# A change to a kernel

A Trainium2 kernel in Tile for eight cores. Each change is traced through the code before it is run; then its result is given, and at the end why.

## The inputs

From the reference program:

~~~python
kernel_name = 'mk_decoder_postln_d1_seqx_r4_1db7b8'
~~~

The reference program's inputs, by name, type and shape, before any split over the cores:

~~~text
x: bfloat16 [8, 512, 256]
ctx_1024: bfloat16 [8, 512, 256]
L0_attn_Wq: bfloat16 [256, 256]
L0_attn_Wkv: bfloat16 [256, 512]
L0_attn_q_g: bfloat16 [16]
L0_attn_q_b: bfloat16 [16]
L0_attn_k_g: bfloat16 [16]
L0_attn_k_b: bfloat16 [16]
L0_attn_Wwin: bfloat16 [256, 32]
L0_attn_bwin: bfloat16 [32]
L0_attn_Wout: bfloat16 [256, 256]
L0_ffn_router_w: bfloat16 [8, 256]
L0_ffn_expert_w1: bfloat16 [8, 1024, 256]
L0_ffn_expert_w2: bfloat16 [8, 256, 1024]
~~~

## The kernel

This version passes the check below.

~~~python
import concourse.bass as bass
import concourse.tile as tile
from concourse import mybir
from concourse.libnrt import PhysicalAddress, get_dma_mask_from_physical, logical_to_physical_core_id
F32 = mybir.dt.float32
BF = mybir.dt.bfloat16
AF = mybir.ActivationFunctionType
OP = mybir.AluOpType
AX = mybir.AxisListType
CORES = ("core_a", "core_b", "hbm")
NW = 17
KB = 48
EPS = 1e-5
def input_shard_spec():
    return {"x": (CORES, None, None), "ctx_1024": (CORES, None, None)}
def kernel(tc, ins, outs):
    nc = tc.nc
    ins = {k: (v[:] if len(v.shape) == 1 else v[:, :] if len(v.shape) == 2 else v[:, :, :]) for k, v in ins.items()}
    x = ins["x"].flatten_outer_dims()
    ctx = ins["ctx_1024"].flatten_outer_dims()
    out = outs[0][:, :, :]
    V, S, G, T, SY = nc.vector, nc.scalar, nc.gpsimd, nc.tensor, nc.sync
    with tc.sbuf_pool(name="cst", bufs=1) as C, \
         tc.sbuf_pool(name="wk", bufs=2) as W, \
         tc.psum_pool(name="ps", bufs=1) as PS, \
         tc.tile_pool(name="dr", bufs=1, space=bass.MemoryType.DRAM) as DR:
        class Banks:
            def __init__(self, banks):
                self.use(banks)
            def use(self, banks):
                self.banks, self.n = banks, 0
            def __call__(self, dt=F32):
                b = self.banks[self.n % len(self.banks)]
                self.n += 1
                return PS.tile([128, 512] if dt == F32 else [128, 1024], dt, tag=f"b{b}", name=f"b{b}")
        ps = Banks(list(range(8)))
        class Pinned:
            def __init__(self, engine):
                self.engine = engine
            def __getattr__(self, name):
                call = getattr(self.engine, name)
                def pinned(*a, **k):
                    r = call(*a, **k)
                    return tc.keep_in_program_order(r) if isinstance(r, bass.BassInstruction) else r
                return pinned
        V, S, T, SY = Pinned(nc.vector), Pinned(nc.scalar), Pinned(nc.tensor), Pinned(nc.sync)
        xT = C.tile([128, 2, 512], BF, name="xT")
        SY.dma_start(out=xT[:], in_=x[:, :], transpose=True)
        wkv = C.tile([128, 2, 512], BF, name="wkv")
        nc.scalar.dma_start(out=wkv[:], in_=ins["L0_attn_Wkv"].rearrange("(k p) n -> p k n", p=128))
        wwin = C.tile([128, 2, 32], BF, name="wwin")
        nc.scalar.dma_start(out=wwin[:], in_=ins["L0_attn_Wwin"].rearrange("(k p) n -> p k n", p=128))
        bwin = C.tile([1, 32], BF, name="bwin")
        nc.scalar.dma_start(out=bwin[:], in_=ins["L0_attn_bwin"].unsqueeze(0))
        wq = C.tile([128, 2, 256], BF, name="wq")
        SY.dma_start(out=wq[:], in_=ins["L0_attn_Wq"].rearrange("(k p) n -> p k n", p=128))
        gb4 = C.tile([16, 4], BF, name="gb4")
        with nc.allow_non_contiguous_dma(reason="four 16-vectors"):
            for i, nm in enumerate(["k_g", "k_b", "q_g", "q_b"]):
                SY.dma_start(out=gb4[:, i:i + 1], in_=ins["L0_attn_" + nm].unsqueeze(1))
        ident = C.tile([128, 128], BF, name="ident")
        V.memset(ident[:], 1.0)
        G.affine_select(ident[:], ident[:], pattern=[[-1, 128]], compare_op=OP.is_equal, fill=0.0, base=0, channel_multiplier=1)
        every = C.tile([128, 8, 4, 256], BF, name="every")
        flat = every[:].rearrange("p r t n -> p (r t n)")
        vr = flat[:, 0:2176].rearrange("p (b n) -> p b n", b=16)
        z = flat[:, 2176:3328].bitcast(F32).rearrange("p (t w h) -> p t w h", t=4, w=9)
        neg = flat[:, 3328:4096]
        lnc = flat[:, 4096:5120].bitcast(F32)
        rsc = flat[:, 5120:5632]
        ones = C.tile([128, 128], BF, name="ones")
        V.memset(ones[:], 1.0)
        busy = Banks([7])()
        for _ in range(32):
            T.matmul(busy[:, 0:128], ones[:], ones[:], start=True, stop=True)
        V.memset(neg, -1e9)
        bm = C.tile([128, 8, 16], BF, name="bm")
        V.memset(bm[:], 1.0 / 16)
        G.affine_select(bm[:], bm[:], pattern=[[-16, 8], [0, 16]], compare_op=OP.is_ge, fill=0.0, base=0, channel_multiplier=1)
        G.affine_select(bm[:], bm[:], pattern=[[16, 8], [0, 16]], compare_op=OP.is_ge, fill=0.0, base=15, channel_multiplier=-1)
        bmf = bm[:].rearrange("p a b -> p (a b)")
        cm = C.tile([128, 128], BF, name="cm")
        V.tensor_sub(cm[:], ident[:], bmf)
        epsc = C.tile([128, 1], F32, name="epsc")
        V.memset(epsc[:], EPS)
        nhalf = C.tile([128, 1], F32, name="nhalf")
        V.memset(nhalf[:], -0.5)
        rr = C.tile([128, 9], F32, name="rr")
        G.iota(rr[:], pattern=[[1, 9]], base=0, channel_multiplier=0, allow_small_or_imprecise_dtypes=True)
        bmc = C.tile([128, 32], BF, name="bmc")
        V.memset(bmc[:], 0.0)
        V.tensor_copy(bmc[:, 0:8], bm[:, :, 0])
        ex = C.tile([128, 4, 128], BF, name="ex")
        for n in range(4):
            V.tensor_copy(ex[:, n].rearrange("p (a b) -> p a b", a=8), ident[:, 32 * n:32 * n + 8].unsqueeze(2).broadcast_to([128, 8, 16]))
        hm = C.tile([128, 4], F32, name="hm")
        V.tensor_add(hm[:], bm[:, 0:4, 0], bm[:, 4:8, 0])
        V.tensor_scalar(hm[:], hm[:], 16.0, None, OP.mult)
        rep = C.tile([16, 8, 16], BF, name="rep")
        V.tensor_copy(rep[:], ident[0:16, 0:16].unsqueeze(1).broadcast_to([16, 8, 16]))
        zr = C.tile([8, 16, 17], BF, name="zr")
        V.memset(zr[:], 0.0)
        V.memset(zr[:, :, 16], 1.0)
        km = C.tile([128, 2, 4, 528], BF, name="km")
        V.memset(km[:, :, :, 0:8], 0.0)
        V.memset(km[:, :, :, 520:528], 0.0)
        vs = C.tile([128, 4, 2, 8, 17], BF, name="vs")
        V.memset(vs[:, :, :, :, 16], 1.0)
        eb = C.tile([128, 4, 16, 64], BF, name="eb")
        (G.memset(eb[:].rearrange("p a b c -> p (a b c)").bitcast(F32), 0.0))
        tiny = C.tile([128, 1], F32, name="tiny")
        S.activation(tiny[:], ones[:, 0:1], AF.Silu)
        pd = DR.tile([512, KB * 16], BF, name="pd")
        vd = DR.tile([528, 272], BF, name="vd")
        for t in range(4):
            S.dma_start(out=pd[t * 128:(t + 1) * 128, :], in_=neg)
        SY.dma_start(out=vd[0:8, :], in_=zr[:].rearrange("p h d -> p (h d)"))
        SY.dma_start(out=vd[520:528, :], in_=zr[:].rearrange("p h d -> p (h d)"))
        ctxT = C.tile([128, 2, 512], BF, name="ctxT")
        SY.dma_start(out=ctxT[:], in_=ctx[:, :], transpose=True)
        xtok = C.tile([128, 4, 256], BF, name="xtok")
        SY.dma_start(out=xtok[:], in_=x.rearrange("(t p) n -> p t n", p=128))
        ctok = C.tile([128, 4, 256], BF, name="ctok")
        SY.dma_start(out=ctok[:], in_=ctx.rearrange("(t p) n -> p t n", p=128))
        wout = C.tile([128, 2, 256], BF, name="wout")
        SY.dma_start(out=wout[:], in_=ins["L0_attn_Wout"].rearrange("(k p) n -> p k n", p=128))
        rw8 = C.tile([8, 256], BF, name="rw8")
        SY.dma_start(out=rw8[:], in_=ins["L0_ffn_router_w"])
        qn = C.tile([128, 2, 512], BF, name="qn")
        hbuf = C.tile([128, 2, 8, 256], BF, name="hbuf")
        hb2 = hbuf[:].rearrange("p a b c -> p a (b c)")
        cen, tm = [hb2[:, i].rearrange("p (n s) -> p n s", n=4) for i in range(2)]
        sqs = {}
        def project(i, c):
            wt = (wkv, wq)[i]
            p = ps()
            for k in range(2):
                T.matmul(p[:], wt[:, k, c * 128: (c + 1) * 128], xT[:, k, :], start=(k == 0), stop=(k == 1))
            s_ = W.tile([128, 512], BF, tag="silu", name="silu", bufs=4)
            S.activation(s_[:], p[:], AF.Silu)
            return s_
        def center(n, s_):
            pc = ps()
            T.matmul(pc[:], cm[:], s_[:], start=True, stop=True)
            if n < 2:
                V.tensor_copy(cen[:, n], pc[:])
            else:
                S.activation(cen[:, n], pc[:], AF.Copy)
            sq = W.tile([128, 512], BF, tag="sq", name="sq", bufs=4)
            V.tensor_tensor(sq[:], cen[:, n], cen[:, n], OP.mult)
            sqs[n] = sq
        sk = [project(0, c) for c in range(2)]
        pw = ps()
        for t in range(4):
            for k in range(2):
                T.matmul(pw[:, t * 32:(t + 1) * 32], xT[:, k, t * 128:(t + 1) * 128], wwin[:, k, :], start=(k == 0), stop=False)
            T.matmul(pw[:, t * 32:(t + 1) * 32], ones[0:1, :], bwin[:], start=False, stop=True)
        wp = C.tile([128, 4, 32], F32, name="wp")
        S.activation(wp[:], pw[:, 0:128].rearrange("p (t n) -> p t n", t=4), AF.Silu)
        sq_ = [project(1, c) for c in range(2)]
        th = C.tile([128, 4, 32], F32, name="th")
        S.activation(th[:], wp[:], AF.Tanh, scale=0.5)
        center(0, sk[0])
        wid = C.tile([128, 4, 16], F32, name="wid")
        V.tensor_scalar(wid[:], th[:, :, 0:16], 4.0, 4.5, OP.mult, OP.add)
        shp = C.tile([128, 4, 16], F32, name="shp")
        V.tensor_scalar(shp[:], th[:, :, 16:32], 4.75, 5.25, OP.mult, OP.add)
        pen = C.tile([128, 4, NW, 16], BF, name="pen")
        pb = C.tile([128, 4, KB, 16], BF, name="pb")
        def slopes(t):
            zt = z[:, t:t + 2]
            V.tensor_tensor(zt, wid[:, t:t + 2].unsqueeze(2).broadcast_to([128, 2, 9, 16]),
                            rr[:].unsqueeze(1).unsqueeze(3).broadcast_to([128, 2, 9, 16]), OP.subtract)
            V.tensor_tensor(zt, zt, shp[:, t:t + 2].unsqueeze(2).broadcast_to([128, 2, 9, 16]), OP.mult)
        def penalties(t):
            V.tensor_scalar(pen[:, t:t + 2, 8:17], z[:, t:t + 2], -1.0, 5000.0, OP.add, OP.mult)
            V.tensor_copy(pen[:, t:t + 2, 0:8], pen[:, t:t + 2, 16:8:-1])
            for u in (t, t + 1):
                dst = bass.AP(pd.tensor, pd.offset + u * 128 * KB * 16, [[32 * KB * 16, 4], [(KB + 1) * 16, 32], [1, NW * 16]])
                SY.dma_start(out=dst, in_=pen[:, u].rearrange("p w h -> p (w h)"))
        def band(t):
            SY.dma_start(out=pb[:, t:t + 2].rearrange("p t k h -> p t (k h)"), in_=pd[t * 128:(t + 2) * 128, :].rearrange("(t p) n -> p t n", p=128))
        slopes(0)
        center(1, sk[1])
        center(2, sq_[0])
        S.activation(z[:, 0:2], z[:, 0:2], AF.Tanh, scale=0.5)
        center(3, sq_[1])
        penalties(0)
        slopes(2)
        for t in range(0, 4, 2):
            p = ps()
            for j in range(2):
                for k in range(2):
                    T.matmul(p[:, j * 256:(j + 1) * 256], xT[:, k, (t + j) * 128:(t + j + 1) * 128], wkv[:, k, 256:512], start=(k == 0), stop=(k == 1))
            for j in range(2):
                S.activation(vs[:, t + j, :, :, 0:16].rearrange("p i j d -> p j i d"),
                             p[:, j * 256:(j + 1) * 256].rearrange("p (j i d) -> p j i d", j=8, i=2), AF.Silu)
        SY.dma_start(out=vd[8:520, :].rearrange("(t p) n -> p t n", p=128), in_=vs[:].rearrange("p t i j d -> p t (i j d)"))
        band(0)
        for i in range(2):
            vsrc = bass.AP(vd.tensor, vd.offset + 136 * i, [[272, KB], [32 * 272, 16], [1, 136]])
            SY.dma_start(out=vr[64 * i:64 * i + KB], in_=vsrc)
        gbf = C.tile([128, 4], F32, name="gbf")
        pg = ps()
        T.matmul(pg[:, 0:4], rep[:].rearrange("p a b -> p (a b)"), gb4[:], start=True, stop=True)
        V.tensor_scalar(gbf[:, 2:4], pg[:, 2:4], 0.25, None, OP.mult)
        V.tensor_copy(gbf[:, 0:2], pg[:, 0:2])
        bh = C.tile([128, 4], F32, name="bh")
        V.tensor_scalar(bh[:], hm[:], gbf[:, 1:2], None, OP.mult)
        pv = ps()
        for n in range(4):
            T.matmul(pv[32 * n:32 * n + 32, :], bmc[:], sqs[n][:], start=True, stop=True)
        S.activation(lnc, pv[:], AF.Ln, bias=epsc[:])
        def ranged(lo, hi, banks):
            w = hi - lo
            ps = Banks(banks)
            S.activation(rsc[:, lo:hi], lnc[:, lo:hi], AF.Exp, scale=-0.5)
            for c in range(2):
                pr = ps()
                for i in range(2):
                    n = 2 * i + c
                    T.matmul(pr[:, i * w:(i + 1) * w], ex[:, n, :], rsc[:, lo:hi], start=True, stop=True)
                for i in range(2):
                    n = 2 * i + c
                    V.scalar_tensor_tensor(tm[:, n, lo:hi], pr[:, i * w:(i + 1) * w], gbf[:, 2 * i:2 * i + 1], cen[:, n, lo:hi], OP.mult, OP.mult)
                for v in (2, 3, 0, 1):
                    if v == 2 or (v == 1 and lo == 0):
                        S.activation(km[:, c, v, 8 + lo:8 + hi], tm[:, c, lo:hi], AF.Identity, bias=bh[:, v:v + 1], scale=hm[:, v:v + 1])
                    else:
                        (G if v == 3 else V).tensor_scalar(km[:, c, v, 8 + lo:8 + hi], tm[:, c, lo:hi], gbf[:, 1:2], hm[:, v:v + 1], OP.add, OP.mult)
                V.tensor_scalar(qn[:, c, lo:hi], tm[:, 2 + c, lo:hi], gbf[:, 3:4], None, OP.add)
        ranged(0, 144, [5, 6])
        S.activation(z[:, 2:4], z[:, 2:4], AF.Tanh, scale=0.5)
        penalties(2)
        band(2)
        V, S, T, SY = nc.vector, nc.scalar, nc.tensor, nc.sync
        w1T = C.tile([128, 8, 2, 1024], BF, name="w1T")
        w2T = C.tile([128, 8, 8, 256], BF, name="w2T")
        for e in range(8):
            for dst, nm in ((w1T, "w1"), (w2T, "w2")):
                d = SY.dma_start(out=dst[:, e], in_=ins["L0_ffn_expert_" + nm][e], transpose=True)
                tc.keep_in_program_order(d)
        cneg = C.tile([128, 128], BF, name="cneg")
        G.memset(cneg[:], 0.0)
        G.affine_select(cneg[:], cneg[:], pattern=[[-1, 128]], compare_op=OP.is_ge, fill=-1e10, base=0, channel_multiplier=1)
        rw = C.tile([128, 2, 8], F32, name="rw")
        rwm = C.tile([8, 1], F32, name="rwm")
        V.tensor_reduce(rwm[:], rw8[:], AX.X, OP.add)
        V.tensor_scalar(rwm[:], rwm[:], 1.0 / 256, None, OP.mult)
        rwc = C.tile([8, 256], F32, name="rwc")
        V.tensor_scalar(rwc[:], rw8[:], rwm[:], None, OP.subtract)
        identf = C.tile([128, 128], F32, name="identf")
        G.tensor_copy(identf[:], ident[:])
        prw = ps()
        for k in range(2):
            T.transpose(prw[:, k * 8:(k + 1) * 8], rwc[:, k * 128:(k + 1) * 128], identf[0:8, 0:8])
        V.tensor_copy(rw[:], prw[:, 0:16].rearrange("p (k e) -> p k e", k=2))
        mean = C.tile([128, 128], BF, name="mean")
        G.memset(mean[:], 1.0 / 256)
        pm = ps()
        for k in range(2):
            T.matmul(pm[:], mean[:], ctxT[:, k, :], start=(k == 0), stop=(k == 1))
        for k in range(2):
            V.tensor_tensor(ctxT[:, k], ctxT[:, k], pm[:], OP.subtract)
        tri = C.tile([128, 128], BF, name="tri")
        G.memset(tri[:], 1.0)
        G.affine_select(tri[:], tri[:], pattern=[[1, 128]], compare_op=OP.is_ge, fill=0.0, base=0, channel_multiplier=-1)
        io = C.tile([128, 256], BF, name="io")
        G.iota(io[:], pattern=[[1, 256]], base=1, channel_multiplier=0, allow_small_or_imprecise_dtypes=True)
        tw = C.tile([128, 4, 8, 2], BF, name="tw")
        for j in range(2):
            G.iota(tw[:, j::2, :, 0], pattern=[[0, 2], [0, 8]], base=128 * j + 1, channel_multiplier=1, allow_small_or_imprecise_dtypes=True)
        Mk = C.tile([128, 4, 8], BF, name="Mk")
        x2h = C.tile([128, 4, 256], BF, name="x2h")
        x2l = C.tile([128, 4, 256], BF, name="x2l")
        ybuf = C.tile([128, 2, 2, 256], BF, name="ybuf")
        yT = C.tile([128, 2, 2, 256], BF, name="yT")
        G.memset(yT[:].rearrange("p a b c -> p (a b c)").bitcast(F32), 0.0)
        G.memset(ybuf[:].rearrange("p a b c -> p (a b c)").bitcast(F32), 0.0)
        mine = C.tile([128, 4, 256], BF, name="mine")
        def ln_stats(src):
            st = W.tile([128, 6], F32, tag="bst", name="bst", bufs=4)
            mv = W.tile([128, 2], F32, tag="bmv", name="bmv", bufs=4)
            V.bn_stats(st[:], src)
            V.bn_aggr(mv[:], st[:])
            r = W.tile([128, 1], F32, tag="r2", name="r2", bufs=4)
            V.tensor_scalar(r[:], mv[:, 1:2], EPS, None, OP.add)
            G.tensor_tensor(r[:], r[:], nhalf[:], OP.pow)
            return mv, r
        def norm(dst, src, mv, r, eng=V):
            eng.tensor_scalar(dst, src, mv[:, 0:1], r[:], OP.subtract, OP.mult)
        def transpose2(ps, dst, src, dt=BF):
            p = ps(dt=dt)
            for k in range(2):
                T.transpose(p[:, k * 128:(k + 1) * 128], src[:, k * 128:(k + 1) * 128], (ident if dt == BF else identf)[:])
            S.activation(dst, p[:, 0:256].rearrange("p (k n) -> p k n", k=2), AF.Copy)
        busy = Banks([7])()
        def warm(*srcs):
            for src in srcs:
                T.matmul(busy[:, 0:src.shape[-1]], ident[:], src, start=True, stop=True)
        def attn(t):
            ps = Banks([2 * t, 2 * t + 1] if t < 2 else [4, 5]) if t < 3 else Banks([6, 5])
            E = eb[:, t].rearrange("p (c g j) k -> p g c j k", c=2, g=2)
            pbt = pb[:, t].rearrange("p k (c g j) -> p g c j k", c=2, g=2)
            mx = W.tile([128, 2, 8], BF, tag="mx", name="mx", bufs=4)
            scs = []
            for g in range(2):
                sc = ps()
                scs.append(sc)
                T.matmul(sc[:, 0:384].rearrange("p (c j k) -> p c j k", c=2, j=4), ident[:], pbt[:, g], start=True, stop=True)
                for c in range(2):
                    for b in range(4):
                        o = t * 128 + b * 32
                        T.matmul(sc[b * 32:(b + 1) * 32, c * 192:(c + 1) * 192].rearrange("p (j k) -> p j k", j=4),
                                 qn[64 * g:64 * g + 64, c, o:o + 32], km[64 * g:64 * g + 64, c, :, o:o + KB],
                                 start=False, stop=True, skip_group_check=True)
            for g in range(2):
                s3 = scs[g][:, 0:384].rearrange("p (h k) -> p h k", k=KB)
                V.tensor_reduce(mx[:, g], s3, AX.X, OP.max, negate=True)
                T.matmul(scs[g][:, 0:384], ident[:], mx[:, g].unsqueeze(2).broadcast_to([128, 8, KB]),
                         start=False, stop=True, skip_group_check=True)
                for c in range(2):
                    S.activation(E[:, g, c, :, 0:KB], scs[g][:, c * 192:(c + 1) * 192].rearrange("p (j k) -> p j k", j=4), AF.Exp)
                yield
            E = eb[:, t]
            pt = ps(dt=BF)
            at = W.tile([128, 8, 128], BF, tag="at", name="at", bufs=3)
            for u in range(2):
                for j in range(4 * u, 4 * u + 4):
                    T.transpose(pt[:, j * 128:(j + 1) * 128], E[:, 2 * j:2 * j + 2, :].rearrange("p a k -> p (a k)"), ident[:])
            for u in range(2):
                S.activation(at[:, 4 * u:4 * u + 4], pt[:, u * 512:u * 512 + 512].rearrange("p (j n) -> p j n", j=4), AF.Copy)
            warm(*[E[:, 8 * u:8 * u + 8, :].rearrange("p a k -> p (a k)") for u in range(2)])
            yield
            pos = [ps(), ps()]
            for j in range(8):
                for i in range(2):
                    for b in range(4):
                        T.matmul(pos[i][b * 32:(b + 1) * 32, j * 17:(j + 1) * 17], at[64 * i:64 * i + KB, j, b * 32:(b + 1) * 32],
                                 vr[64 * i:64 * i + KB, 4 * t + b, j * 17:(j + 1) * 17], start=True, stop=True)
            yield
            warm(at[:, 0:4].rearrange("p j n -> p (j n)"))
            ri = W.tile([128, 2, 8], F32, tag="ri", name="ri", bufs=4)
            ob = W.tile([128, 8, 2, 16], BF, tag="ob", name="ob", bufs=4)
            for i in range(2):
                po3 = pos[i][:, 0:136].rearrange("p (h d) -> p h d", d=17)
                V.reciprocal(ri[:, i], po3[:, :, 16])
                V.tensor_tensor(ob[:, :, i], po3[:, :, 0:16], ri[:, i].unsqueeze(2).broadcast_to([128, 8, 16]), OP.mult)
            yield
            oT = W.tile([128, 2, 128], BF, tag="oT", name="oT", bufs=4)
            transpose2(ps, oT[:], ob[:].rearrange("p j i d -> p (j i d)"))
            pz = ps()
            for c in range(2):
                T.matmul(pz[:, 0:256], oT[:, c, :], wout[:, c, :], start=(c == 0), stop=(c == 1))
            yield
            tz = W.tile([128, 256], F32, tag="tz", name="tz", bufs=2)
            S.activation(tz, pz[:, 0:256], AF.Tanh, scale=0.5)
            V.scalar_tensor_tensor(tz, tz, 1.0, pz[:, 0:256], OP.add, OP.mult)
            y1 = W.tile([128, 256], F32, tag="y1", name="y1", bufs=3)
            V.scalar_tensor_tensor(y1[:], tz, 0.5, xtok[:, t, :], OP.mult, OP.add)
            yield
            y1b = W.tile([128, 256], BF, tag="y1b", name="y1b", bufs=4)
            S.activation(y1b[:], y1[:], AF.Copy)
            y1T = W.tile([128, 2, 128], BF, tag="y1T", name="y1T", bufs=4)
            transpose2(ps, y1T[:], y1b[:])
            warm(y1b[:], y1b[:])
            mv, r = ln_stats(y1[:])
            yield
            n = (t + 1) * 128
            pq = ps()
            for k in range(2):
                T.matmul(pq[:, 0:n], y1T[:, k, :], ctxT[:, k, 0:n], start=(k == 0), stop=False)
            T.matmul(pq[:, n - 128:n], ident[:], cneg[:], start=False, stop=True)
            warm(y1T[:].rearrange("p k n -> p (k n)"))
            ss = W.tile([128, 1], F32, tag="ss", name="ss", bufs=4)
            m = W.tile([128, 1], F32, tag="m", name="m", bufs=4)
            V.tensor_reduce(m[:], pq[:, 0:n], AX.X, OP.max, negate=True)
            r16 = W.tile([128, 1], F32, tag="r16", name="r16", bufs=4)
            V.tensor_scalar(r16[:], r[:], 1.0 / 16, None, OP.mult)
            V.tensor_tensor(m[:], m[:], r16[:], OP.mult)
            yield
            P = W.tile([128, 512], BF, tag="P", name="P", bufs=3)
            S.activation(P[:, 0:n], pq[:, 0:n], AF.Exp, bias=m[:], scale=r16[:], accum_out=ss[:])
            x1 = W.tile([128, 256], F32, tag="x1", name="x1", bufs=4)
            nb = W.tile([128, 1], F32, tag="nb", name="nb", bufs=4)
            V.scalar_tensor_tensor(nb[:], mv[:, 0:1], -1.0, r[:], OP.mult, OP.mult)
            S.activation(x1[:], y1[:], AF.Identity, bias=nb[:], scale=r[:])
            yield
            pt = ps(dt=BF)
            for i in range(t + 1):
                T.transpose(pt[:, i * 128:(i + 1) * 128], P[:, i * 128:(i + 1) * 128], ident[:])
            PT = W.tile([128, 512], BF, tag="PT", name="PT", bufs=2)
            S.activation(PT[:, 0:n], pt[:, 0:n], AF.Copy)
            warm(P[:, 0:n])
            passed.add(t)
            if len(passed) == 4:
                S.activation(W.tile([128, 1], BF, tag="gl", name="gl")[:], PT[:, n - 1:n], AF.Gelu)
            pa = ps()
            for i in range(t + 1):
                T.matmul(pa[:, 0:256], PT[:, i * 128:(i + 1) * 128], ctok[:, i, :], start=(i == 0), stop=(i == t))
            yield
            y2 = W.tile([128, 256], F32, tag="y2", name="y2", bufs=2)
            V.reciprocal(ss[:], ss[:])
            V.scalar_tensor_tensor(y2[:], pa[:, 0:256], ss[:], x1[:], OP.mult, OP.add)
            yield
            y2T = W.tile([128, 2, 128], F32, tag="y2T", name="y2T", bufs=2)
            transpose2(ps, y2T[:], y2[:], F32)
            mv, r = ln_stats(y2[:])
            yield
            pr_ = ps()
            for k in range(2):
                T.matmul(pr_[:, 0:8], y2T[:, k, :], rw[:, k, :], start=(k == 0), stop=(k == 1))
            rs_ = W.tile([128, 8], F32, tag="rs_", name="rs_", bufs=4)
            V.tensor_copy(rs_[:], pr_[:, 0:8])
            m8 = W.tile([128, 8], F32, tag="m8", name="m8", bufs=4)
            V.max(m8[:], rs_[:])
            V.tensor_scalar(Mk[:, t], rs_[:], m8[:, 1:2], None, OP.is_ge)
            routed.add(t)
            dd = W.tile([128, 1], F32, tag="dd", name="dd", bufs=4)
            V.tensor_sub(dd[:], m8[:, 1:2], m8[:, 0:1])
            V.tensor_tensor(dd[:], dd[:], r[:], OP.mult)
            x2 = W.tile([128, 256], F32, tag="x2", name="x2", bufs=3)
            if t < 2:
                norm(x2[:], y2[:], mv, r)
            else:
                nb = W.tile([128, 1], F32, tag="nb2", name="nb2", bufs=2)
                V.scalar_tensor_tensor(nb[:], mv[:, 0:1], -1.0, r[:], OP.mult, OP.mult)
                S.activation(x2[:], y2[:], AF.Identity, bias=nb[:], scale=r[:])
            S.activation(x2h[:, t], x2[:], AF.Copy)
            G.tensor_tensor(x2l[:, t], x2[:], x2h[:, t], OP.subtract)
            S.activation(dd[:], dd[:], AF.Tanh, scale=0.5)
            yield
            e1 = W.tile([128, 8], F32, tag="e1", name="e1", bufs=4)
            E = V if t < 2 else G
            E.tensor_scalar(e1[:], rs_[:], m8[:, 0:1], None, OP.is_equal)
            wb = W.tile([128, 1], F32, tag="wb", name="wb", bufs=4)
            E.tensor_scalar(wb[:], dd[:], 0.5, 0.5, OP.mult, OP.add)
            E.tensor_scalar(e1[:], e1[:], dd[:], None, OP.mult)
            if t < 2:
                V.scalar_tensor_tensor(tw[:, t, :, 1], Mk[:, t], wb[:], e1[:], OP.mult, OP.subtract)
            else:
                mw = W.tile([128, 8], F32, tag="mw", name="mw", bufs=2)
                G.tensor_scalar(mw[:], Mk[:, t], wb[:], None, OP.mult)
                G.tensor_tensor(tw[:, t, :, 1], mw[:], e1[:], OP.subtract)
            yield
        I32 = mybir.dt.int32
        ET = mybir.EngineType
        shc = C.tile([1, 4], I32, name="shc")
        for i, c in enumerate((1, 2, 128, 256)):
            G.memset(shc[:, i:i + 1], c)
        eps = Banks([0, 1, 2])
        Rs, pouts, xss, PTs = {}, {}, {}, {}
        opened = []
        def phases(i):
            ps = eps
            h, e = divmod(i, 8)
            rn = T.shape_register(16 * h + e)
            P = W.tile([128, 2, 256], BF, tag="Pe", name="Pe", bufs=3)
            for j in range(2):
                V.tensor_scalar(P[:, j, :], io[:], Rs[h][:, j, e:e + 1], None, OP.is_equal)
            yield
            px = ps()
            for k in range(2):
                for j in range(2):
                    T.matmul(px[:, k * 256:(k + 1) * 256].shape_from_register(rn), x2h[:, 2 * h + j, k * 128:(k + 1) * 128],
                             P[:, j, :].shape_from_register(rn), start=(j == 0), stop=(j == 1))
            pi = ps()
            for c in range(2):
                for j in range(2):
                    T.matmul(pi[:, 2 * c:2 * c + 2], P[:, j, c * 128:(c + 1) * 128], tw[:, 2 * h + j, e, :], start=(j == 0), stop=(j == 1))
            yield
            xs = W.tile([128, 2, 256], BF, tag="xs", name="xs", bufs=3)
            rv = V.shape_register(8 * h + e)
            V.tensor_copy(xs[:].shape_from_register(rv), px[:].rearrange("p (k n) -> p k n", k=2).shape_from_register(rv))
            inf = W.tile([128, 4], F32, tag="inf", name="inf", bufs=3)
            V.tensor_copy(inf[:], pi[:, 0:4])
            xss[i] = xs
            yield
            PT = W.tile([128, 2, 256], BF, tag="PT8", name="PT8", bufs=5)
            for c in range(2):
                (G if c and h and i not in (11, 12) else V).tensor_scalar(PT[:, c], io[:], inf[:, 2 * c:2 * c + 1], inf[:, 2 * c + 1:2 * c + 2], OP.is_equal, OP.mult)
            PTs[i] = PT
        def lists(h):
            t0, ps = 2 * h, eps
            pr = ps()
            for j in range(2):
                T.matmul(pr[0:1, 16:24], ones[:, 0:1], Mk[:, t0 + j], start=(j == 0), stop=(j == 1))
            for j in range(2):
                T.matmul(pr[:, j * 8:(j + 1) * 8], tri[:], Mk[:, t0 + j], start=True, stop=(j == 0))
                if j:
                    T.matmul(pr[:, 8:16], ones[:], Mk[:, t0], start=False, stop=True)
            yield
            cf = W.tile([1, 16], F32, tag="cf", name="cf")
            V.tensor_scalar(cf[:, 8:16], pr[0:1, 16:24], 128.0, 127.0, OP.is_gt, OP.mult)
            ci = W.tile([1, 20], I32, tag="ci", name="ci")
            V.tensor_copy(ci[:, 16:20], shc[:])
            V.tensor_scalar(ci[:, 0:8], pr[0:1, 16:24], 1.0, None, OP.max)
            V.tensor_scalar(ci[:, 8:16], cf[:, 8:16], 1.0, None, OP.add)
            R = W.tile([128, 2, 8], F32, tag="R", name="R", bufs=2)
            V.tensor_tensor(R[:], pr[:, 0:16].rearrange("p (t e) -> p t e", t=2), Mk[:, t0:t0 + 2], OP.mult)
            Rs[h] = R
            if h:
                yield
            else:
                opened.append(phases(0))
                next(opened[0])
            _, cnt = nc.values_load_multi_w_load_instructions(ci[:, :], engines=(ET.PE, ET.Activation, ET.DVE), min_val=1, max_val=256,
                                                              skip_runtime_bounds_check_because="the counts are clamped to 1..256")
            one, two, c128, c256 = cnt[16:20]
            for e in range(0, 8, 4):
                T.move_shape([T.shape_register(16 * h + e + i) for i in range(4)], [[(one, cnt[e + i])] for i in range(4)])
            for e in range(0, 8, 4):
                T.move_shape([T.shape_register(16 * h + 8 + e + i) for i in range(4)], [[(one, cnt[8 + e + i])] for i in range(4)])
            for e in range(0, 8, 4):
                S.move_shape([S.shape_register(16 * h + e + i) for i in range(4)], [[(one, cnt[e + i]), (c256, two)] for i in range(4)])
            for e in range(0, 8, 4):
                S.move_shape([S.shape_register(16 * h + 8 + e + i) for i in range(4)], [[(one, cnt[8 + e + i]), (c128, two)] for i in range(4)])
            yield
            if not h:
                next(opened[0])
            for e in range(0, 8, 4):
                V.move_shape([V.shape_register(8 * h + e + i) for i in range(4)], [[(one, cnt[e + i]), (c256, two)] for i in range(4)])
            yield
        def accumulator(h):
            t0 = 2 * h
            pout = Banks([3 + 4 * h])()
            pouts[h] = pout[:].rearrange("p (t n) -> p t n", t=2)
            for i, part in enumerate((x2h, x2l)):
                tc.keep_in_program_order(T.matmul(pout[:], ident[:], part[:, t0:t0 + 2].rearrange("p t n -> p (t n)"), start=(i == 0), stop=True,
                                                  skip_group_check=i > 0))
        def experts():
            ps = eps
            def start():
                d0, d1 = opened[0], phases(1)
                next(d0)
                next(d1)
                yield
                next(d1)
                while len(passed) < 4:
                    yield
                up(0)
                yield
                for g in (d1, d0, d1):
                    next(g, None)
                yield
            def dispatch(i):
                for _ in phases(i):
                    pass
            def up(i):
                h, e = divmod(i, 8)
                rn, ra, hb, xs = T.shape_register(16 * h + e), S.shape_register(16 * h + e), hbuf[:, e % 2], xss[i]
                for f in range(0, 8, 2):
                    p = ps()
                    for g in range(2):
                        for k in range(2):
                            T.matmul(p[:, g * 256:(g + 1) * 256].shape_from_register(rn), w1T[:, e, k, (f + g) * 128:(f + g + 1) * 128],
                                     xs[:, k, :].shape_from_register(rn), start=(k == 0), stop=(k == 1))
                    S.activation(hb[:, f:f + 2, :].shape_from_register(ra), p[:].rearrange("p (g n) -> p g n", g=2).shape_from_register(ra), AF.Gelu)
            def down(i):
                h, e = divmod(i, 8)
                rn, ra, hb, yt = T.shape_register(16 * h + e), S.shape_register(16 * h + e), hbuf[:, e % 2], yT[:, e % 2]
                py = ps()
                for k in range(2):
                    for f in range(8):
                        T.matmul(py[:, k * 256:(k + 1) * 256].shape_from_register(rn), w2T[:, e, f, k * 128:(k + 1) * 128],
                                 hb[:, f, :].shape_from_register(rn), start=(f == 0), stop=(f == 7))
                S.activation(yt[:].shape_from_register(ra), py[:].rearrange("p (k n) -> p k n", k=2).shape_from_register(ra), AF.Copy)
            def turn(i):
                h, e = divmod(i, 8)
                rt, rc, rv, yt, yb = (T.shape_register(16 * h + 8 + e), S.shape_register(16 * h + 8 + e),
                                      V.shape_register(8 * h + e), yT[:, e % 2], ybuf[:, e % 2])
                pt = ps()
                py = pt[:, 0:128].bitcast(BF)
                for k in range(2):
                    T.transpose(py[:, k * 128:(k + 1) * 128], yt[:, k, 0:128], ident[:])
                p1 = pt[:, 256:512]
                for k in range(2):
                    T.matmul(p1[:, k * 128:(k + 1) * 128].shape_from_register(rt), yt[:, k, 128:256], ident[:].shape_from_register(rt), start=True, stop=True)
                V.tensor_copy(yb[:, 0], py)
                S.activation(yb[:, 1].rearrange("p (k n) -> p k n", k=2).shape_from_register(rc),
                             p1.rearrange("p (k n) -> p k n", k=2).shape_from_register(rc), AF.Copy)
            def combine(i):
                h, e = divmod(i, 8)
                rc, yb, PT = T.shape_register(16 * h + 8 + e), ybuf[:, e % 2], PTs[i]
                for j in range(2):
                    T.matmul(pouts[h][:, j], PT[:, 0, j * 128:(j + 1) * 128], yb[:, 0], start=False, stop=True, skip_group_check=True)
                for j in range(2):
                    for k in range(2):
                        T.matmul(pouts[h][:, j, k * 128:(k + 1) * 128].shape_from_register(rc), PT[:, 1, j * 128:(j + 1) * 128],
                                 yb[:, 1, k * 128:(k + 1) * 128].shape_from_register(rc), start=False, stop=True, skip_group_check=True)
            def finish_(h):
                st = W.tile([128, 2, 6], F32, tag="fst", name="fst", bufs=2)
                mv = W.tile([128, 2, 2], F32, tag="fmv", name="fmv", bufs=2)
                r = W.tile([128, 2], F32, tag="fr", name="fr", bufs=2)
                nb = W.tile([128, 1], F32, tag="fnb", name="fnb", bufs=2)
                for j in range(2):
                    V.bn_stats(st[:, j], pouts[h][:, j])
                for j in range(2):
                    V.bn_aggr(mv[:, j], st[:, j])
                V.tensor_scalar(r[:], mv[:, :, 1], EPS, None, OP.add)
                G.tensor_tensor(r[:], r[:], nhalf[:].broadcast_to([128, 2]), OP.pow)
                yield
                yield
                V.scalar_tensor_tensor(nb[:], mv[:, 1, 0:1], -1.0, r[:, 1:2], OP.mult, OP.mult)
                pin = tc.keep_in_program_order
                pin(S.activation(mine[:, 2 * h + 1, :], pouts[h][:, 1], AF.Identity, bias=nb[:], scale=r[:, 1:2]))
                pin(V.tensor_scalar(mine[:, 2 * h, :], pouts[h][:, 0], mv[:, 0, 0:1], r[:, 0:1], OP.subtract, OP.mult))
                yield
            yield from start()
            pre, end = None, None
            for i in range(16):
                if i == 0:
                    order(False)
                if {2, 3} <= ready and len(ps.banks) == 3:
                    ps.banks = [0, 1, 2, 4, 5, 6]
                if i + 2 < 16:
                    dispatch(i + 2)
                    yield
                if i + 1 < 16:
                    up(i + 1)
                    yield
                if i > 1:
                    if i in (2, 10):
                        accumulator(i // 8)
                    combine(i - 2)
                    yield
                if i:
                    turn(i - 1)
                    yield
                down(i)
                yield
                if pre is None and i >= 2:
                    while not {2, 3} <= ready:
                        yield
                    pre = lists(1)
                    next(pre)
                elif pre is not None:
                    next(pre, None)
                if i == 3:
                    tc.keep_in_program_order(nc.vector.memset(every[0:1, 0, 0, 0:1], 0.0))
                if i == 9:
                    end = finish_(0)
                if end is not None:
                    next(end, None)
            combine(14)
            turn(15)
            yield
            combine(15)
            yield
            yield from finish_(1)
        def run(gens):
            live = list(gens)
            while live:
                for g in list(live):
                    if next(g, "end") == "end":
                        live.remove(g)
        def delayed(g, n):
            for _ in range(n):
                yield
            yield from g
        ready, passed, routed = set(), set(), set()
        def tile_(t):
            yield from attn(t)
            ready.add(t)
        def order(fixed):
            nonlocal V, S, T
            V, S, T = [Pinned(e) if fixed else e for e in (nc.vector, nc.scalar, nc.tensor)]
        def moe():
            while not {0, 1} <= routed:
                yield
            order(True)
            yield from lists(0)
            yield from experts()
        def ranges():
            for i, (lo, hi) in enumerate(((144, 328), (328, 512))):
                ranged(lo, hi, [2 + 2 * i, 3 + 2 * i])
                yield
            G.memset(hbuf[:].rearrange("p a b c -> p (a b c)").bitcast(F32), 0.0)
        run([tile_(0), ranges()] + [delayed(tile_(t), n) for t, n in ((1,1),(2,3),(3,4))] + [moe()])
        CH = [list(range(8))]
        ENG = [mybir.EngineType.SP, mybir.EngineType.Activation, mybir.EngineType.Pool]
        pid = nc.partition_id(engines=ENG)
        with tc.collective(replica_groups=CH, shared_outs=[every[:]], sems=5) as cc:
            for h in range(2):
                inc = [0] * 4
                for arm in tc.SwitchCoreId([mybir.EngineType.Pool], n=128):
                    r = arm.logical % 8
                    dst = logical_to_physical_core_id(arm.logical - r, arm.node_id_4, trn_type="TRN2")
                    mask = get_dma_mask_from_physical(arm.pa.phys, dst)
                    to = PhysicalAddress.from_phys(dst)
                    cc.remote_dma(every[:, r, 2 * h:2 * h + 2], mine[:, 2 * h:2 * h + 2, :], remote_sem=cc.sems[h * (1 + r // 2)],
                                  pid=to.pnc, routing_id=to.rid, dma_engine_mask=mask)
                    inc[r // 2] += bin(mask).count("1") if arm.logical < 8 else 0
                o = out.rearrange("r (t p) n -> p r t n", p=128)
                with tc.If(pid == 0):
                    if h == 0:
                        cc.wait_inc(cc.sems[0], sum(inc), acquire=[every[:, :, 0:2]])
                        for t in range(2):
                            SY.dma_start(out=o[:, :, t], in_=every[:, :, t, :])
                    else:
                        for q in range(4):
                            cc.wait_inc(cc.sems[1 + q], inc[q], acquire=[every[:, 2 * q:2 * q + 2, 2:4]])
                            for t in range(2, 4):
                                (SY, S)[q % 2].dma_start(out=o[:, 2 * q:2 * q + 2, t], in_=every[:, 2 * q:2 * q + 2, t, :])
~~~

## The check

Each version is built for the chip and then run in the instruction-level simulator with its race detector on. The run must end, and the outputs must be finite and agree with the reference within bounds. A version can fail by a data race, a semaphore race, a deadlock, NaN or inf, wrong values, a read of memory that it has not written, or a refusal by the build. The simulator fills memory that was never written with NaN and refuses most reads of bytes that still belong to an earlier tile. Tile gives a tile its slot at its first write; tiles of one tag take their slots in the order in which the code first writes them, while other ready work may be reordered; a deadlock over slots is found when the kernel is built.

## Change 1, to the kernel above

~~~diff
--- before.py
+++ after.py
@@ -442,6 +442,7 @@
                 mw = W.tile([128, 8], F32, tag="mw", name="mw", bufs=2)
                 G.tensor_scalar(mw[:], Mk[:, t], wb[:], None, OP.mult)
                 G.tensor_tensor(tw[:, t, :, 1], mw[:], e1[:], OP.subtract)
+            weighed.add(t)
             yield
         I32 = mybir.dt.int32
         ET = mybir.EngineType
@@ -517,6 +518,8 @@
                 S.move_shape([S.shape_register(16 * h + 8 + e + i) for i in range(4)], [[(one, cnt[8 + e + i]), (c128, two)] for i in range(4)])
             yield
             if not h:
+                while not {0, 1} <= weighed:
+                    yield
                 next(opened[0])
             for e in range(0, 8, 4):
                 V.move_shape([V.shape_register(8 * h + e + i) for i in range(4)], [[(one, cnt[e + i]), (c256, two)] for i in range(4)])
@@ -535,10 +538,10 @@
                 next(d0)
                 next(d1)
                 yield
-                next(d1)
                 while len(passed) < 4:
                     yield
                 up(0)
+                next(d1)
                 yield
                 for g in (d1, d0, d1):
                     next(g, None)
@@ -658,7 +661,7 @@
             for _ in range(n):
                 yield
             yield from g
-        ready, passed, routed = set(), set(), set()
+        ready, passed, routed, weighed = set(), set(), set(), set()
         def tile_(t):
             yield from attn(t)
             ready.add(t)
@@ -676,7 +679,8 @@
                 ranged(lo, hi, [2 + 2 * i, 3 + 2 * i])
                 yield
             G.memset(hbuf[:].rearrange("p a b c -> p (a b c)").bitcast(F32), 0.0)
-        run([tile_(0), ranges()] + [delayed(tile_(t), n) for t, n in ((1,1),(2,3),(3,4))] + [moe()])
+        m = moe()
+        run([tile_(0), ranges(), delayed(tile_(1), 1), m, delayed(tile_(2), 3), m, delayed(tile_(3), 4)])
         CH = [list(range(8))]
         ENG = [mybir.EngineType.SP, mybir.EngineType.Activation, mybir.EngineType.Pool]
         pid = nc.partition_id(engines=ENG)
~~~

### Trace

1. Hunks in order.
 - `attn` gains `weighed.add(t)` after the writes of `tw[:, t, :, 1]`.
 - `lists(0)` gains `while not {0, 1} <= weighed: yield` before the second `next(opened[0])`, which issues px and pi of expert 0.
 - `start()` moves the second `next(d1)` (px and pi of expert 1, tags b0 to b2) from before the `passed` wait to after `up(0)`.
 - The set `weighed` is created.
 - `run` gets one generator `m` twice, after tile 1 and after tile 2.

2. Can listing `m` twice break `run`? `list(live)` is iterated, so each entry is advanced separately. At exhaustion `live.remove(g)` drops one entry, the other returns "end" on its own turn and is dropped too. No generator calls itself. Sound.

3. Rounds, with k the round of tile 0's first `ln_stats`. Tiles 1, 2, 3 trail by 1, 3, 4. Router is k+6 and `tw` is k+7 for tile 0. Tile 1 is routed in k+7 and weighed in k+8. Tile 3 passes in k+7 and writes `tw` in k+11.
 - k+7: `m` slot one traces pr; slot two traces cf, ci, R, P of expert 0 and the register loads.
 - k+8: tile 1 writes `tw`, then slot one traces px0 and pi0 and the V shapes; slot two runs d0's third step and d1's first.
 - k+9: `up(0)` and px1, pi1; then xs1, PT0, PT1.
 - k+10: `order(False)`, `dispatch(2)`; then `up(1)`.

4. Could pi0 read `tw[:, 1, :, 1]` before it is written? pi0 lies behind the new loop, and `weighed.add(1)` follows the write. Column 0 comes from the earlier iota. px0 reads `x2h`, written in the segment that adds to `routed`, before its yield. Mk is written before `routed.add`. Every byte has a writer traced earlier.

5. Does `up(0)` have `xss[0]`? d0 steps: P in lists, px/pi in lists, xs in `start()` with `xss[i] = xs`. Yes. d1 steps: P, then px/pi after `up(0)`, then xs and PT by `(d1, d0, d1)`. d0's fourth step is PT. `xss[1]` exists before `up(1)`. V shapes are set before d0's third step.

6. Banks 0, 1, 2: pr 0, px0 1, pi0 2, `up(0)` 0, 1, 2, 0, then px1 1, pi1 2. Readers of pr, px0 and pi0 are all traced before `up(0)`; each Gelu follows its matmuls. So no pinned PE write waits on a reader traced later. In the old order px1 and pi1 held banks 0 and 1 across `up(0)`; that forward wait is gone. Tile 0 and tile 1 request no bank after `routed`, so banks 0 to 2 are free of them.

7. Do work tags meet a forward wait under earlier pinning? Tile order among themselves is unchanged. Round k+7 is newly pinned for tiles 2 and 3: tile 2 writes y2 (2 slots), whose tile 0 copy is last read in k+6; tile 3 takes bank 5 after tile 2's pt was read in k+6, and PT's second-previous copy, tile 1's, was read in k+4. These resolve backwards. Moe tags: xs needs 3 at most, Pe 3, PT8 covers i-2 to i+2, which is 5.

8. `order(False)` now falls in k+10 while tile 3 still has router and `tw` work. Unpinned work keeps tracked dependencies. Does moe take banks 4 to 6 too early? `ps.banks` widens only when `{2, 3} <= ready`; that is k+12 for tile 3, so at i = 2. At that point `down(1)` has been read in its own segment, so any index after the change lands on a bank with readers already traced.

9. Early moe steps read only half 0: `x2h`, `x2l`, `tw` of tiles 0 and 1, accumulator in bank 3, which tile 1 has left. Half 1 begins with `lists(1)` behind `while not {2, 3} <= ready`; `dispatch(8)` comes at i = 6, after the V shapes at i = 5.

10. `up(0)` writes hbuf, which holds cen and tm. `ranges` ends with the memset in its third turn, many rounds earlier. The memset of `every` at i = 3 follows all vr reads in the trace. Both aliases stay ordered.

11. Last trips: `combine(15)` and `finish_(1)` are untouched, and the collective follows `run`. The riskiest access is pi0's read of `tw`; `while not {0, 1} <= weighed` closes it. No fault is found, so a pass is forecast, with a residual chance of a slot cycle under the changed pinning.

Verdict before the run: it passes the check (chance of passing: 88 in 100).

### Result

The version passed the check.

## Why change 1 passed

A near version deadlocked:

~~~text
concourse.bass_interp.DeadlockException: Deadlock detected!
Tile b0_1359 (needed by I-1360, InstMatmult from kernel.py::43) is waiting for a slot of tag 'b0' (without tag= or offset=, a tile's tag is its name) of pool 'ps' (bufs=1); all of that tag's slots are held by b0_1343.
Tile Pe_1666 (needed by I-1667, InstTensorScalarPtr from kernel.py::460) is waiting for a slot of tag 'Pe' (without tag= or offset=, a tile's tag is its name) of pool 'wk' (bufs=3); all of that tag's slots are held by Pe_1417, Pe_1505, Pe_1582.
If the tiles on a line above must be live at the same time, raise bufs= for their tag or give some of them another tag.
[cut]
~~~

From that version to this one:

~~~diff
--- before.py
+++ after.py
@@ -443,4 +443,5 @@
                 G.tensor_scalar(mw[:], Mk[:, t], wb[:], None, OP.mult)
                 G.tensor_tensor(tw[:, t, :, 1], mw[:], e1[:], OP.subtract)
+            weighed.add(t)
             yield
         I32 = mybir.dt.int32
@@ -518,4 +519,6 @@
             yield
             if not h:
+                while not {0, 1} <= weighed:
+                    yield
                 next(opened[0])
             for e in range(0, 8, 4):
@@ -536,8 +539,8 @@
                 next(d1)
                 yield
-                next(d1)
                 while len(passed) < 4:
                     yield
                 up(0)
+                next(d1)
                 yield
                 for g in (d1, d0, d1):
@@ -659,5 +662,5 @@
                 yield
             yield from g
-        ready, passed, routed = set(), set(), set()
+        ready, passed, routed, weighed = set(), set(), set(), set()
         def tile_(t):
             yield from attn(t)
~~~

The place that could break is expert 1's dispatch under pinned queues. In the near version `next(d1)` put px1 in b0 and pi1 in b1 before `up(0)`, whose four tiles take b2, b0, b1, b2. The second needs px1's reader, the `xs` copy, traced one `m` turn later. With `m` listed twice, tile 2's router segment falls between: its pinned `V.tensor_copy(rs_[:], pr_[:, 0:8])` stands ahead of that copy on V, and its `pr_` matmul stands behind `up(0)` on T. That closes a cycle.

The ids fit: tile 1343, four matmuls, tile 1348, four matmuls, tile 1353, four matmuls, the Gelu 1358, tile 1359, I-1360. So b0_1343 is likely px1 and b0_1359 the second tile of `up(0)`. The message names the slots, not the rest of the cycle; the Pe line is likely a consequence.

With `next(d1)` after `up(0)`, the calls take b0, b1, b2, b0, then b1 and b2, and every earlier holder has its reader traced first. The rule, from the message and the code: a pinned queue must not wait for a slot whose release sits behind that queue. The original kernel advanced `moe()` once per round, last, so `up(0)` was traced only in round k+11, after tile 3's last instructions, and no tile's V work lay between it and the copy in k+12.

On a chip. No chip run of this version is shown, and a pass in the simulator leaves that open.

The trace in hindsight. The forecast was right. Step 6 decided it: px1 and pi1 "held banks 0 and 1 across `up(0)`; that forward wait is gone". It did not name tile 2's `rs_` copy in round k+9, which turns the forward wait into a cycle. Step 11 names the wrong access as the riskiest and credits a guard that never has to wait in "`while not {0, 1} <= weighed` closes it": by step 3 tile 1 writes `tw` in k+8 before slot one of `m`, so the loop is met at its first test; the order in the `run` list already keeps that read. The riskiest place was the bank order of `next(d1)` and `up(0)`. The rounds, tag counts and bank orders in steps 3 and 6 to 9 recount correctly. The pass settles the residual doubt over a slot cycle for this version.

To carry over. When a change interleaves one generator's pinned work more tightly with others, list for each tile taken from a bufs=1 tag its last reader. Check that no instruction pinned ahead of that reader depends on work queued behind the next claimant of the slot.
